# A change to a kernel

A Trainium2 kernel in raw Bass. Each change is traced through the code before it is run; then its result is given, and at the end why.

## The inputs

From the reference program:

~~~python
kernel_name = 'mk_seq_preln_d1_jaxref_r4_3ba65b'
~~~

The reference program's inputs, by name, type and shape:

~~~text
L0_attn_x: float32 [32, 512, 256]
L0_attn_Wq: float32 [256, 256]
L0_attn_bq: float32 [256]
L0_attn_Wk: float32 [256, 256]
L0_attn_bk: float32 [256]
L0_attn_Wv: float32 [256, 256]
L0_attn_bv: float32 [256]
L0_attn_Wo: float32 [256, 256]
L0_attn_bo: float32 [256]
L0_attn_W1: float32 [256, 1024]
L0_attn_b1: float32 [1024]
L0_attn_W2: float32 [1024, 256]
L0_attn_b2: float32 [256]
L0_attn_ln1_w: float32 [256]
L0_attn_ln1_b: float32 [256]
L0_attn_ln2_w: float32 [256]
L0_attn_ln2_b: float32 [256]
L0_ffn_tile_sigs: float32 [8, 32]
L0_ffn_W: float32 [8, 256, 256]
L0_ffn_b: float32 [8, 256]
~~~

## The kernel

This version passes the check below. Parts that the changes do not touch are left out, as marked.

~~~python
from contextlib import ExitStack
import math
import numpy as np
import concourse.bass as bass
from concourse import mybir
F32 = mybir.dt.float32
F32R = mybir.dt.float32r
I32 = mybir.dt.int32
U32 = mybir.dt.uint32
ALU = mybir.AluOpType
ACT = mybir.ActivationFunctionType
AX_X = mybir.AxisListType.X
P = 128
NB, L, D = 32, 512, 256
NT = L // P
KD = D // P
NH, HD = 16, 16
NPAIR = NH // 2
DFF = 1024
NM = DFF // P
NE, DPOS = 8, 32
# ... lines 22 to 25 left out
LOWEST = float(np.finfo(np.float32).min)
VW = HD + 1
MAX_AT = 6
SCORES_AT = ((0, 0), (0, 1), (0, 2), (0, 3), (1, 0))
# ... lines 30 to 43 stand in the diff
MAX_ROW = 3 * HD
def shape_constants():
    r = np.arange(P)
    parts = {}
    parts["ident"] = np.eye(P)
    q, k = r[:, None], r[None, :]
    parts["mask"] = np.concatenate([np.where(k >= q, 0.0, MASKED), np.where(k <= q, 0.0, MASKED)], 1)
    for name, stack, part in (("sel_qh", Q_STACK, "hi"), ("sel_ql", Q_STACK, "lo"),
# ... lines 52 to 59 left out
        parts[name] = m.reshape(P, -1)
    kcol = np.zeros((P, 1))
    for par in range(2):
        kcol[64 * par + MAX_ROW:64 * par + MAX_ROW + 2] = -1.0
    parts["minus_one_rows"] = kcol
# ... lines 65 to 73 stand in the diff
    div = np.exp((np.arange(0, DPOS, 2, dtype=np.float32) *
                  np.float32(-math.log(10000.0) / DPOS)).astype(np.float64)).astype(np.float32)
    ang = pos * div
    code = np.zeros((L, DPOS), np.float32)
    code[:, 0::2], code[:, 1::2] = np.sin(ang), np.cos(ang)
    codeT = np.zeros((P, L))
    codeT[:DPOS] = code.T
    parts["position_code"] = codeT
    at, cols = {}, 0
    for name, a in parts.items():
        at[name] = (cols, cols + a.shape[1])
        cols += a.shape[1]
    return np.ascontiguousarray(np.concatenate(list(parts.values()), 1).astype(np.float32)), at
def build(nc, x, Wq, bq, Wk, bk, Wv, bv, Wo, bo, W1, b1, W2, b2, ln1_w, ln1_b, ln2_w, ln2_b,
          sigs, We, be, consts, at, scratch, out):
    ctx = ExitStack()
    with ctx:
        def sb(name, shape, dt=F32):
            return ctx.enter_context(nc.sbuf_tensor(name, shape, dt))
        def sem(name):
            return ctx.enter_context(nc.semaphore(name))
        score_bank = [ctx.enter_context(nc.psum_tensor(f"score_bank{i}", [P, 512], F32)) for i in range(4)]
        ffn_bank = [ctx.enter_context(nc.psum_tensor(f"ffn_bank{i}", [P, 512], F32)) for i in range(2)]
        mix_bank = [ctx.enter_context(nc.psum_tensor(f"mix_bank{i}", [P, 512], F32)) for i in range(2)]
        input_bank = score_bank[0:2]
        select_bank = [score_bank[0:2] + ffn_bank, ffn_bank + score_bank[2:4]]
        ident = sb("ident", [P, P])
# ... lines 101 to 109 left out
        w2 = sb("w2", [P, NM, D])
# ... lines 111 to 116 left out
        x_in = sb("x_in", [P, NT, D])
# ... lines 118 to 123 left out
        nT_h = sb("nT_h", [P, KD, L], F32R)
        nT_l = sb("nT_l", [P, KD, L], F32R)
        qk_h = sb("qk_h", [P, 2, L], F32R)
        qk_l = sb("qk_l", [P, 2, L], F32R)
        q_pad = sb("q_pad", [P, NPAIR, 2, L], F32R)
        k_stack = sb("k_stack", [P, NPAIR, L], F32R)
        v_ones = sb("v_ones", [P, NT, NH * VW + HD])
        probs = sb("probs", [P, 4, 7 * 2 * P])
        ctxT = sb("ctxT", [P, 4, L])
        cn_h = sb("cn_h", [P, KD, L], F32R)
        cn_l = sb("cn_l", [P, KD, L], F32R)
# ... lines 135 to 143 left out
        mv2 = sb("mv2", [P, NT, 2])
        var1 = sb("var1", [P, 2, NT])
        scale1 = sb("scale1", [P, 2, NT])
        minus_mean1 = sb("minus_mean1", [P, NT])
# ... lines 148 to 161 stand in the diff
        wqkv_raw = staged[:, 0:KD * 3 * D].rearrange("p (k n) -> p k n", k=KD)
        wo_raw = staged[:, 1536:1536 + KD * D].rearrange("p (k n) -> p k n", k=KD)
        w1_raw = staged[:, 2048:2048 + KD * DFF].rearrange("p (k n) -> p k n", k=KD)
        route = staged[:, 4096:4096 + 1024]
        ncst = consts.shape[1]
        cst = stage2[:, 0:ncst]
        assert ncst <= NM * L
        def const(name):
            return cst[:, at[name][0]:at[name][1]]
        LEAD = 1
        loaded = sem("loaded")
        dve_step = sem("dve_step")
        pool_step = sem("pool_step")
        setup_mm = sem("setup_mm")
        setup_dve = sem("setup_dve")
        ready = sem("ready")
        PER = {}
        def counted(name, n):
            s = sem(name)
            PER[id(s)] = n
            return s
        x_loaded = counted("x_loaded", 16)
        x_used = counted("x_used", 1)
# ... lines 185 to 210 left out
        ctxq_ready = counted("ctxq_ready", NT)
# ... lines 212 to 221 left out
        n2Th_done = counted("n2Th_done", KD)
        n2Tl_done = counted("n2Tl_done", KD)
        up_ready = counted("up_ready", NM)
# ... lines 225 to 231 stand in the diff
        bn1_step = counted("bn1_step", NT)
        maxhi_step = counted("maxhi_step", 4)
# ... lines 234 to 237 left out
        sign_done = sem("sign_done")
        def until(eng, s, b, k):
            eng.wait_ge(s, b * PER[id(s)] + k)
        passed = {"DVE": sem("passed_by_dve"), "Pool": sem("passed_by_pool")}
# ... lines 242 to 254 stand in the diff
        p2_rstd = sem("p2_rstd")
# ... lines 256 to 283 stand in the diff
                                     .rearrange("p (c e) -> p c e", e=NE) for i in (0, 32, 64))
        r_small = route[:, at_small + 96:at_small + 108].rearrange("p (a c) -> p a c", c=NT)
# ... lines 286 to 293 stand in the diff
        def col(v, n):
# ... lines 295 to 302 stand in the diff
            sp.dma_start(x_in[:, :, :], x_rows[0]).then_inc(x_loaded, 16)
            sp.dma_start(cst, consts).then_inc(loaded, 16)
            sp.dma_start(wqkv_raw[:, :, 0:D], Wq.rearrange("(k p) n -> p k n", p=P)).then_inc(loaded, 16)
            sp.dma_start(wqkv_raw[:, :, D:2 * D], Wk.rearrange("(k p) n -> p k n", p=P)).then_inc(loaded, 16)
            sp.dma_start(wqkv_raw[:, :, 2 * D:], Wv.rearrange("(k p) n -> p k n", p=P)).then_inc(loaded, 16)
            sp.dma_start(wo_raw, Wo.rearrange("(k p) n -> p k n", p=P)).then_inc(loaded, 16)
            sp.dma_start(w1_raw, W1.rearrange("(k p) n -> p k n", p=P)).then_inc(loaded, 16)
            sp.dma_start(w2[:, :, :], W2.rearrange("(k p) n -> p k n", p=P)).then_inc(loaded, 16)
            sp.dma_start(qkv_bias[:, 0:2], col(bq, 2), allow_slow_non_contiguous=True).then_inc(loaded, 16)
            sp.dma_start(qkv_bias[:, 2:4], col(bk, 2), allow_slow_non_contiguous=True).then_inc(loaded, 16)
            sp.dma_start(qkv_bias[:, 4:6], col(bv, 2), allow_slow_non_contiguous=True).then_inc(loaded, 16)
            sp.dma_start(b1_col[:, :], col(b1, NM), allow_slow_non_contiguous=True).then_inc(loaded, 16)
            for i, v in enumerate((ln1_w, ln1_b, ln2_w, ln2_b)):
                sp.dma_start(ln_col[:, i, :], col(v, KD), allow_slow_non_contiguous=True).then_inc(loaded, 16)
            for row, v in ((bo_row, bo), (b2_row, b2)):
                sp.dma_start(row[:, :], v.partition_broadcast(P)).then_inc(loaded, 16)
            sp.dma_start(route[0:DPOS, 0:NE], sigs.rearrange("t p -> p t"), allow_slow_non_contiguous=True).then_inc(loaded, 16)
            sp.dma_start(ident[:, :], consts[:, at["ident"][0]:at["ident"][1]]).then_inc(loaded, 16)
            def attention(b, ahead):
                if ahead:
                    until(sp, x_used, b, 1)
                    sp.dma_start(x_in[:, :, :], x_rows[b + 1]).then_inc(x_loaded, 16)
                for half in range(2):
                    until(sp, maxT_done, b, half + 1)
                    for par in range(2):
                        for part in range(2):
                            row = 64 * par + MAX_ROW + part
                            src = 8 * par + 4 * part
                            sp.dma_start(
# ... lines 332 to 355 stand in the diff
            nc.gpsimd.memset(minus_half[:, :, :], -0.5).then_inc(pool_step, 1)
            nc.gpsimd.memset(eps_col[:, :], EPS).then_inc(pool_step, 1)
            nc.gpsimd.memset(all_ones[:, :].bitcast(F32), 1.0).then_inc(pool_step, 1)
            nc.gpsimd.memset(q_pad[:, :, :, :].bitcast(F32), 0.0).then_inc(pool_step, 1)
            pool.wait_ge(pool_step, 1)
            nc.gpsimd.memset(v_ones[:, :, 0:NH * VW].rearrange("p t (h w) -> p t h w", w=VW)[:, :, :, 0:1],
# ... lines 362 to 381 left out
            def norm2(c):
# ... lines 383 to 388 left out
                for t in range(NT):
                    nc.gpsimd.tensor_scalar(normed[:, t, :], x2[:, t, :], minus_mean2[:, t:t + 1], scale2[:, t:t + 1],
                                            ALU.add, ALU.mult).then_inc(n2_ready, 1)
            def residual2(c):
                until(pool, n2_ready, c, NT)
                apart(pool, "Pool")
                nc.gpsimd.tensor_tensor(x2[:, :, :], x2[:, :, :], x_b2[:, :, :], ALU.add).then_inc(residual_ready, 1)
            def residuals(b):
# ... lines 397 to 399 left out
                for t in range(NT):
                    nc.gpsimd.tensor_tensor(x_b2[:, t, :], x_in[:, t, :], b2_row[:, :], ALU.add)
                for t in range(NT):
                    last = nc.gpsimd.tensor_scalar(x1[:, t, :], x_in[:, t, :], minus_mean1[:, t:t + 1],
                                                   scale1[:, 0, t:t + 1], ALU.add, ALU.mult)
                last.then_inc(x_used, 1)
                until(pool, x_used, b, 1)
                apart(pool, "Pool")
# ... lines 408 to 413 stand in the diff
                    apart(pool, "Pool")
                    blocks = probs[:, p % 4, 0:12 * P].rearrange("p (a h q) -> p a h q", h=2, q=P)
                    same, after = blocks[:, :, 0, :], blocks[:, :, 1, :]
                    last = probs[:, p % 4, 12 * P:14 * P].rearrange("p (a q) -> p a q", q=P)
                    for part, n, sign in ((same, 6, 1), (last, 2, 1), (after, 6, -1)):
                        done = nc.gpsimd.affine_select(
                            out=part, in_=part, compare_op=ALU.is_ge, fill=0.0,
# ... lines 421 to 429 left out
            with pool.Fori(1, NB - 1) as b:
                norm2(b - 1)
# ... lines 432 to 475 stand in the diff
            nc.scalar.activation(route[0:DPOS, 8:16], route[0:DPOS, 0:NE], ACT.Sign).then_inc(sign_done, 1)
            act.wait_ge(ready, 2)
            def round_banks(c, ready_sem, banks, dst, done_sem):
                for k in range(KD):
                    until(act, ready_sem, c, k + 1)
                    nc.scalar.activation(dst[:, k, :], banks[k][:, :], ACT.Copy).then_inc(done_sem, 1)
            def qk_hi(b, g):
                for i in range(2):
                    until(act, qk_ready, b, 2 * g + i + 1)
                    nc.scalar.activation(qk_h[:, i, :], ffn_bank[i][:, :], ACT.Identity,
                                         bias=qkv_bias[:, 2 * i + g:2 * i + g + 1]).then_inc(qkh_done, 1)
            def values(b):
                for u in range(2):
                    until(act, v_ready, b, u + 1)
                    dst = v_ones[:, 2 * u:2 * u + 2, 0:NH * VW].rearrange("p t (h w) -> p t h w", w=VW)[:, :, :, 1:VW]
                    nc.scalar.activation(dst, ffn_bank[u][:, :].rearrange("p (t h d) -> p t h d", t=2, d=HD),
                                         ACT.Copy).then_inc(v_done, 1)
            def stacks_out(b, pairs):
                for p in pairs:
# ... lines 495 to 497 left out
                    nc.scalar.activation(q_pad[64:P, p, 1, :], bank[64:P, :], ACT.Copy).then_inc(qsel_done, 1)
                    if p in ACT_K:
                        until(act, sel_ready, b, 2 * p + 2)
                        nc.scalar.activation(k_stack[:, p, :], select_bank[p // 4][(2 * p + 1) % 4][:, :], ACT.Identity,
                                             bias=minus_one_rows[:, 0:1]).then_inc(ksel_by_act, 1)
            def gelu(c, m):
                until(act, up_ready, c, m + 1)
                nc.scalar.activation(hidden[:, m, :], ffn_bank[m % 2][:, :], ACT.Gelu_apprx_tanh,
                                     bias=b1_col[:, m:m + 1]).then_inc(gelu_done, 1)
            def max_out(b, half):
# ... lines 508 to 510 left out
                nc.scalar.activation(maxT[:, :], mix_bank[half][0:16, :], ACT.Copy).then_inc(maxT_done, 1)
            def exps(b, p):
                for kc in range(NT):
                    until(act, sT_ready, b, NT * p + kc + 1)
                    if kc == 0 and p >= 4 and p % 2 == 0:
                        until(act, ctx_ready, b, p // 2 - 1)
# ... lines 517 to 527 stand in the diff
                    values(b)
# ... lines 529 to 535 stand in the diff
                if c is not None:
                    round_banks(c, n2T_ready, mix_bank, cn_h, n2Th_done)
# ... lines 538 to 549 left out
                if ahead:
                    round_banks(b + 1, nT_ready, input_bank, nT_h, nTh_done)
            round_banks(0, nT_ready, input_bank, nT_h, nTh_done)
            iteration(0, None, True)
            with act.Fori(1, NB - 1) as b:
# ... lines 555 to 582 stand in the diff
            def link(ins):
                steps[0] += 1
                ins.then_inc(dve_step, 1)
                dve.wait_ge(dve_step, steps[0])
            def stats(b):
                until(dve, x_loaded, b, 16)
                for t in range(NT):
                    nc.vector.bn_stats(stats1[:, t, :], x_in[:, t, :]).then_inc(bn1_step, 1)
# ... lines 591 to 629 left out
            nc.vector.tensor_tensor(r_onehot, r_cand, spread(r_small[:, 1, :]), ALU.is_equal).then_inc(setup_dve, 1)
# ... lines 631 to 638 left out
            for e in range(NE - 1):
                link(nc.vector.tensor_tensor(r_start[:, e + 1:e + 2], r_start[:, e:e + 1], r_groups[:, e:e + 1],
                                             ALU.add))
            link(nc.vector.memset(r_gexp, 0.0))
            for e in range(1, NE):
                link(nc.vector.scalar_tensor_tensor(r_gexp, const("unit_iota"), r_start[:, e:e + 1], r_gexp,
                                                    ALU.is_ge, ALU.add))
            nc.vector.tensor_copy(unit_expert[:, :], r_gexp)
            link(nc.vector.tensor_scalar(r_start, r_start, float(SLOTS), None, ALU.mult))
# ... lines 648 to 653 stand in the diff
            link(nc.vector.tensor_copy(r_small[:, 1, :], r_int[:, NT:2 * NT]))
            link(nc.vector.scalar_tensor_tensor(r_small[:, 2, :], r_small[:, 1, :], -float(SLOTS), r_small[:, 0, :],
                                                ALU.mult, ALU.add))
            for c in range(NT):
                nc.vector.tensor_scalar(r_row[:, c, :], const("slot_of_row"), r_small[:, 2, c:c + 1], None,
                                        ALU.is_equal)
                last = nc.vector.tensor_scalar(r_group[:, c, :], const("unit_iota"), r_small[:, 1, c:c + 1],
                                               const("position_plus_1")[:, c:c + 1], ALU.is_equal, ALU.mult)
# ... lines 662 to 673 stand in the diff
                until(dve, hi_done, c, k + 1)
                nc.vector.tensor_tensor(lo[:, k, :], banks[k][:, :], hi[:, k, :].bitcast(F32), ALU.subtract)\
                    .then_inc(lo_done, 1)
            def rest_of_banks(c, banks, hi, hi_done, lo, lo_done):
                for k in range(KD):
                    rest_of_bank(c, k, banks, hi, hi_done, lo, lo_done)
            def normalise(c):
                for t in range(NT):
                    until(dve, ctxq_ready, c, t + 1)
                    heads = score_bank[t][:, :].rearrange("p (h w) -> p h w", w=32)
                    nc.vector.reciprocal(inv_sum[:, t, :].unsqueeze(2), heads[:, :, 0:1]).then_inc(inv_step, 1)
# ... lines 685 to 706 left out
            def aggregate2(c):
# ... lines 708 to 714 left out
                nc.vector.tensor_scalar(var2[:, :], mv2[:, :, 1], EPS, None, ALU.add).then_inc(mv2_ready, 1)
            def k_stack_of(b, p):
# ... lines 717 to 719 left out
                nc.vector.tensor_scalar(k_stack[:, p, :], select_bank[p // 4][(2 * p + 1) % 4][:, :],
                                        minus_one_rows[:, 0:1], None, ALU.add).then_inc(ksel_done, 1)
            def head_max(b, h):
                until(dve, s_ready, b, h + 1)
                apart(dve, "DVE")
                for t in range(NT):
                    bank = score_bank[2 * (h % 2) + t // 2]
                    c0 = 2 * P * (t % 2)
                    lo = P if t == 0 else 0
                    block_ = bank[:, c0 + lo:c0 + 2 * P]
                    last = nc.vector.tensor_tensor_reduce(
                        out=block_, in0=block_, in1=mask[:, lo:2 * P],
                        scale=1.0, scalar=LOWEST, op0=ALU.add, op1=ALU.max, accum_out=row_max[:, t, h:h + 1])
                last.then_inc(max_done, 1)
            def max_split(b, half):
# ... lines 735 to 738 left out
                for par in range(2):
                    until(dve, maxhi_step, b, 2 * half + par + 1)
                    hi = max_hi[:, :, half, par, :].bitcast(F32)
# ... lines 742 to 745 left out
            def outputs(c, u):
                if u == 0:
                    until(dve, residual_ready, c, 1)
                    dve.wait_ge(y_free, LEAD + c)
                until(dve, down_ready, c, u + 1)
                nc.vector.tensor_tensor(y[:, 2 * u:2 * u + 2, :].rearrange("p t d -> p (t d)"),
                                        ffn_bank[u][:, :],
                                        x2[:, 2 * u:2 * u + 2, :].rearrange("p t d -> p (t d)"), ALU.add)\
                    .then_inc(y_done, 1)
# ... lines 755 to 775 stand in the diff
                    qk_lo(b, 0, 1)
                if c is not None:
                    normalise(c)
                if c is not None:
                    rest_of_banks(c, mix_bank, cn_h, cTh_done, cn_l, cTl_done)
# ... lines 781 to 788 left out
                    after_attention(c, 1)
                    aggregate2(c)
# ... lines 791 to 797 stand in the diff
                    qk_lo(b, 1, 1)
                    head_max(b, 1)
# ... lines 800 to 822 left out
                if b is not None:
                    save_ctx(b, 2)
                    if ahead:
                        rest_of_banks(b + 1, input_bank, nT_h, nTh_done, nT_l, nTl_done)
                    save_ctx(b, 3)
            rest_of_banks(0, input_bank, nT_h, nTh_done, nT_l, nTl_done)
            iteration(0, None, True)
            with dve.Fori(1, NB - 1) as b:
# ... lines 831 to 841 stand in the diff
                    dve.wait_ge(p2_bn, m * RUN + (j + 1))
                    apart(dve, "DVE")
# ... lines 844 to 866 stand in the diff
                    nc.vector.tensor_tensor(
                        rows_out[i % 2][:, 2 * u:2 * u + 2, :].rearrange("p t d -> p (t d)"),
# ... lines 869 to 890 stand in the diff
            pe.wait_ge(loaded, 16 * NLOAD)
            for m in range(6):
                for k in range(KD):
                    mm(score_bank[0][:, m:m + 1], wqkv_raw[:, k, P * m:P * m + P], ln_col[:, 1, k:k + 1],
# ... lines 895 to 922 left out
            def split_product(out, pairs):
                terms = [(a[0], a[2]) for a in pairs] + [(a[1], a[2]) for a in pairs] + [(a[0], a[3]) for a in pairs]
# ... lines 925 to 938 left out
            def context_to_rows(c):
                until(pe, ctx_saved, c, 4)
                for t in range(NT):
# ... lines 942 to 944 left out
                    last.then_inc(ctxq_ready, 1)
# ... lines 946 to 1003 left out
            def scores(b, h, c):
# ... lines 1005 to 1013 left out
                for t in range(NT):
                    bank = score_bank[2 * (h % 2) + t // 2]
                    c0 = 2 * P * (t % 2)
                    lo = P if t == 0 else 0
# ... lines 1018 to 1068 left out
            def context(b, g):
# ... lines 1070 to 1074 left out
                for kc in range(NT):
                    n = 2 * P if kc < NT - 1 else P
                    for j in range(4):
                        slot = 2 * (g % 2) + j // 2
                        r0 = 4 * P * kc + n * (j % 2)
                        last = mm(mix_bank[g % 2][32 * j:32 * j + 32, P * kc:P * kc + n],
                                  v_ones[:, kc, VW * (4 * g + j):VW * (4 * g + j) + 32],
                                  probs[:, slot, r0:r0 + n], start=kc == 0, stop=kc == NT - 1,
# ... lines 1083 to 1089 stand in the diff
                    if e >= 4:
                        pe.wait_ge(p2_weights, e - 3)
# ... lines 1092 to 1098 stand in the diff
                    project_qk(b, 0)
                if c is not None:
                    context_to_rows(c)
# ... lines 1102 to 1156 left out
            with pe.Fori(1, NB - 1) as b:
                iteration(b, b - 1, True)
            iteration(NB - 1, NB - 2, False)
# ... lines 1160 to 1188 stand in the diff
        "L0_ffn_tile_sigs", "L0_ffn_W", "L0_ffn_b"]
def kernel(**inputs):
    import concourse.bacc as bacc
# ... lines 1192 to 1194 left out
    for name in _INS:
        a = np.ascontiguousarray(inputs[name])
        arrays[f"in_{name}"] = a
        args.append(nc.dram_tensor(f"in_{name}", a.shape, mybir.dt.from_np(a.dtype), kind="ExternalInput").ap())
# ... lines 1199 to 1205 stand in the diff
    return r.results[0]["out_rows"].reshape(NB, L, D)
~~~

## The check

Each version is built for the chip and then run in the instruction-level simulator with its race detector on. The run must end, and the outputs must be finite and agree with the reference within bounds. A version can fail by a data race, a semaphore race, a deadlock, NaN or inf, wrong values, a read of memory that it has not written, or a refusal by the build. The simulator fills memory that was never written with NaN and refuses most reads of bytes that still belong to an earlier tile.

## Change 1, to the kernel above

~~~diff
--- before.py
+++ after.py
@@ -30,14 +30,13 @@
 STATS_AT = 5
 DOWN_AT = (0, 0, 1, 2, 2, 4, 6, 7)
 ACT_K = (4,)
-SLOTS = 16
-QUADS = P // SLOTS
-RUN = NB // QUADS
-assert RUN == NT
+SLOTS = 4
+RUN = 4
 DEPTH = 8
-AHEAD = 4
-NUNIT = -(-((L + NE * (SLOTS - 1)) // SLOTS) // DEPTH) * DEPTH
-NCOL = NUNIT + 2 * DEPTH
+NUNIT = -(-(-(-(L + NE * (SLOTS - 1)) // SLOTS)) // RUN)
+NCOL = (NUNIT + DEPTH) * RUN
+TAIL = NUNIT % DEPTH
+assert SLOTS * NB == P
 EMPTY = float(1 << 20)
 Q_STACK = ("hi", "lo", "hi")
 K_STACK = ("hi", "hi", "lo")
@@ -65,9 +64,8 @@
     parts["before"] = (q < k).astype(np.float32)
     parts["ones"] = np.ones((P, P))
     parts["unit_iota"] = np.broadcast_to(np.arange(NCOL), (P, NCOL))
-    parts["slot_of_row"] = np.broadcast_to(r // QUADS, (P, P))
-    parts["first_run"] = (r % QUADS - QUADS)[:, None]
-    parts["first_row"] = (L * RUN * (r % QUADS))[:, None] + L * np.arange(RUN)[None, :] - 1
+    parts["slot_of_row"] = np.broadcast_to(r // NB, (P, P))
+    parts["first_row"] = (L * (r % NB) - 1)[:, None]
     parts["position_plus_1"] = r[:, None] + P * np.arange(NT)[None, :] + 1
     parts["expert_rank"] = np.broadcast_to(NE - np.arange(NE), (P, NT, NE)).reshape(P, -1)
     pos = np.arange(L, dtype=np.float32)[:, None]
@@ -148,14 +146,14 @@
         minus_mean2 = sb("minus_mean2", [P, NT])
         var2 = sb("var2", [P, NT])
         scale2 = sb("scale2", [P, NT])
-        row_index = sb("row_index", [P, NCOL, 1 + RUN], I32)
-        gather_rows = sb("gather_rows", [P, DEPTH], I32)
+        row_index = sb("row_index", [P, NCOL], I32)
         scatter_rows = sb("scatter_rows", [P, 2, RUN], I32)
+        y_rows = sb("y_rows", [P, NT], I32)
         unit_expert = sb("unit_expert", [P, NCOL], I32)
-        unit_scale = sb("unit_scale", [P, 2, NT])
-        unit_std = sb("unit_std", [P, 2, NT])
+        unit_scale = sb("unit_scale", [P, RUN, NT])
+        unit_std = sb("unit_std", [P, RUN, NT])
         eps_col = sb("eps_col", [P, 1])
-        unit_shift = sb("unit_shift", [P, 2, NT])
+        unit_shift = sb("unit_shift", [P, RUN, NT])
         assert NH * VW + HD >= (NH - 1) * VW + 32
         staged = probs[:, :, :].rearrange("p a b -> p (a b)")
         stage2 = hidden[:, :, :].rearrange("p a b -> p (a b)")
@@ -225,7 +223,8 @@
         gelu_done = counted("gelu_done", NM)
         down_ready = counted("down_ready", 2)
         y_done = counted("y_done", 2)
-        y_stored = counted("y_stored", 16)
+        y_stored = counted("y_stored", 16 * NT)
+        y_rows_step = counted("y_rows_step", 1)
         y_free = sem("y_free")
         inv_step = counted("inv_step", NT)
         bn2_step = counted("bn2_step", NT)
@@ -242,13 +241,14 @@
         def apart(eng, name):
             eng.sem_inc(passed[name], 1)
         p2_zeroed = sem("p2_zeroed")
+        slots_zeroed = counted("slots_zeroed", 16)
         p2_raw = sem("p2_raw")
+        p2_bias_raw = sem("p2_bias_raw")
         p2_tr = sem("p2_tr")
-        p2_hi = sem("p2_hi")
         p2_bias = sem("p2_bias")
+        p2_bias_ready = sem("p2_bias_ready")
         p2_weights = sem("p2_weights")
-        p2_gather_rows = sem("p2_gather_rows")
-        p2_gather = [sem(f"p2_gather{i}") for i in range(DEPTH)]
+        p2_load = [sem(f"p2_load{i}") for i in range(DEPTH)]
         p2_bn = sem("p2_bn")
         p2_mv = sem("p2_mv")
         p2_std = sem("p2_std")
@@ -256,28 +256,39 @@
         p2_scale = sem("p2_scale")
         p2_norm = sem("p2_norm")
         p2_nT = sem("p2_nT")
-        p2_nTh = sem("p2_nTh")
-        p2_nTl = sem("p2_nTl")
+        p2_copied = sem("p2_copied")
         p2_y = sem("p2_y")
         p2_scatter_rows = sem("p2_scatter_rows")
         p2_out = sem("p2_out")
+        P2_LEAD = 4
         p2_scatter = [sem(f"p2_scatter{i}") for i in range(2)]
         HL = NE * KD * D
-        we_raw = staged[:, 0:HL].rearrange("p (e o d) -> p e o d", e=NE, o=KD)
-        pads = q_pad[:, :, :, :].rearrange("p a b c -> p (a b c)")
-        we_h = pads[:, 0:HL].rearrange("p (e k o) -> p e k o", e=NE, k=KD)
-        we_l = pads[:, HL:2 * HL].rearrange("p (e k o) -> p e k o", e=NE, k=KD)
+        def pair_of_experts(v):
+            return v.rearrange("p (e o d) -> p e o d", e=2, o=KD)
+        we_raw = [pair_of_experts(v) for v in (
+            v_ones[:, :, :].rearrange("p a b -> p (a b)")[:, 0:2 * KD * D],
+            staged[:, HL + NE * D:HL + NE * D + 2 * KD * D],
+            x_in[:, :, :].rearrange("p t d -> p (t d)"),
+            ctxT[:, :, :].rearrange("p a b -> p (a b)")[:, 0:2 * KD * D])]
+        we_T = staged[:, 0:HL]
+        we_of = we_T.rearrange("p (e k o) -> p e k o", e=NE, k=KD)
         bias_parts = k_stack[:, :, :].rearrange("p a b -> p (a b)")[:, 0:NE * D]
         bias_of = bias_parts.rearrange("p (e o) -> p e o", e=NE)
         bias_raw = staged[:, HL:HL + NE * D]
         BIAS_LO = 32
         all_ones = sb("all_ones", [P, P], F32R)
-        rows_in = [(stage2, staged)[i // AHEAD][:, RUN * D * (i % AHEAD):RUN * D * (i % AHEAD + 1)]
-                   .rearrange("p (j d) -> p j d", j=RUN) for i in range(DEPTH)]
+        unit_cols = RUN * D
+        spare = ctxT[:, :, :].rearrange("p a b -> p (a b)")
+        rows_in = [v.rearrange("p (j d) -> p j d", j=RUN) for v in
+                   [stage2[:, unit_cols * i:unit_cols * (i + 1)] for i in range(4)] +
+                   [spare[:, 0:unit_cols], spare[:, unit_cols:2 * unit_cols],
+                    x_in[:, :, :].rearrange("p t d -> p (t d)"), staged[:, HL + NE * D:HL + NE * D + unit_cols]]]
+        assert len(rows_in) == DEPTH
         rows_out = [y, x2]
         unit_normed = [normed, x1]
         p2_banks = [ffn_bank, score_bank[0:2]]
-        p2_T = [(nT_h, nT_l), (cn_h, cn_l)]
+        p2_T = [w2[:, 4 * i:4 * i + 4, :].rearrange("p m d -> p (m d)").rearrange("p (k c) -> p k c", k=KD)
+                for i in range(2)]
         b_wide = route[:, 16:16 + KD * P].rearrange("p (k n) -> p k n", k=KD)
         at_small = 16 + KD * P
         r_score, r_cand, r_onehot = (route[:, at_small + i:at_small + i + NT * NE]
@@ -286,8 +297,8 @@
         r_groups = route[:, at_small + 108:at_small + 116]
         r_start = route[:, at_small + 116:at_small + 124]
         r_gexp = route[:, at_small + 124:at_small + 124 + NCOL]
-        r_tmp = route[:, at_small + 272:at_small + 272 + NCOL]
-        assert NCOL <= 128
+        r_tmp = route[:, at_small + 300:at_small + 300 + NCOL]
+        assert 124 + NCOL <= 300 and at_small + 300 + NCOL <= 1024
         r_int = sb("r_int", [P, 8], I32)
         r_row = staged[:, 5120:5120 + NT * P].rearrange("p (c n) -> p c n", c=NT)
         r_group = staged[:, 5632:5632 + NT * NCOL].rearrange("p (c n) -> p c n", c=NT)
@@ -295,8 +306,10 @@
             return v.rearrange("(m p) -> p m", p=P)
         NLOAD = 19
         x_rows = x.rearrange("b (t p) d -> b p t d", p=P)
-        y_rows = scratch.rearrange("(t p) (b d) -> b p t d", t=NT, b=NB)
-        scratch_runs = scratch.rearrange("l (q r) -> (l q) r", q=QUADS)
+        scratch_rows = scratch.rearrange("a (b d) -> (a b) d", b=NB)
+        batch_slots = scratch.rearrange("a (b d) -> b a d", b=NB)
+        zero_row = consts[DPOS:DPOS + 1, at["position_code"][0]:at["position_code"][0] + D]
+        unit_rows = scratch.rearrange("(m j a) (b d) -> m (a b) j d", j=RUN, a=SLOTS, b=NB)
         block = ctx.enter_context(nc.Block())
         @block.sync
         def _(sp):
@@ -332,24 +345,47 @@
                                 q_pad[row:row + 1, 4 * half:4 * half + 4, par, :].bitcast(F32),
                                 maxT[src:src + 4, :],
                             ).then_inc(max_rows[half], 16)
-            def finish(c):
-                until(sp, y_done, c, 2)
-                sp.dma_start(y_rows[c], y[:, :, :]).then_inc(y_stored, 16)
-                until(sp, y_stored, c, 16)
+            def zero_slots(b):
+                nslots = NUNIT * RUN * SLOTS
+                sp.dma_start(batch_slots[b, 0:nslots], zero_row.broadcast_to([nslots, D])).then_inc(slots_zeroed, 16)
+            def finish(c, more):
+                until(sp, y_stored, c, 16 * NT)
                 sp.sem_inc(y_free, 1)
+                if more:
+                    zero_slots(c + 1)
             sp.sem_inc(y_free, LEAD)
             attention(0, True)
+            zero_slots(0)
             with sp.Fori(1, NB - 1) as b:
                 attention(b, True)
-                finish(b - 1)
+                finish(b - 1, True)
             attention(NB - 1, False)
-            finish(NB - 2)
+            finish(NB - 2, True)
             until(sp, ctx_ready, NB - 1, 4)
-            sp.dma_start(staged[:, 0:HL].rearrange("p (e o d) -> p e o d", e=NE, o=KD),
-                         We.rearrange("e (o p) d -> p e o d", p=P)).then_inc(p2_raw, 16)
+            until(sp, x_used, NB - 1, 1)
+            for i in range(3):
+                sp.dma_start(we_raw[i], We[2 * i:2 * i + 2].rearrange("e (o p) d -> p e o d", p=P))\
+                    .then_inc(p2_raw, 16)
             for part in (0, BIAS_LO):
-                sp.dma_start(bias_raw[part:part + 1, :], be.rearrange("(a e) o -> a (e o)", a=1)).then_inc(p2_raw, 16)
-            finish(NB - 1)
+                sp.dma_start(bias_raw[part:part + 1, :], be.rearrange("(a e) o -> a (e o)", a=1))\
+                    .then_inc(p2_bias_raw, 16)
+            until(sp, ctxq_ready, NB - 1, NT)
+            sp.dma_start(we_raw[3], We[6:8].rearrange("e (o p) d -> p e o d", p=P)).then_inc(p2_raw, 16)
+            finish(NB - 1, False)
+            sp.wait_ge(p2_tr, NE)
+            def load_unit(m, i):
+                sp.dma_start(rows_in[i], unit_rows[m]).then_inc(p2_load[i], 16)
+            for m in range(DEPTH):
+                load_unit(m, m)
+            with sp.Fori(DEPTH, NUNIT - TAIL, DEPTH) as n0:
+                for i in range(DEPTH):
+                    sp.wait_ge(p2_out, 2 * n0 + (2 * (i - DEPTH) + P2_LEAD + 2))
+                    load_unit(n0 + i, i)
+            for i in range(TAIL):
+                sp.wait_ge(p2_out, 2 * (NUNIT - TAIL + i - DEPTH) + P2_LEAD + 2)
+                load_unit(NUNIT - TAIL + i, i)
+            for i in range(DEPTH):
+                sp.wait_ge(p2_load[i], 16 * (NUNIT // DEPTH + (1 if i < TAIL else 0)))
         @block.gpsimd
         def _(pool):
             nc.gpsimd.memset(v_ones[:, :, :], 0.0).then_inc(pool_step, 1)
@@ -408,6 +444,21 @@
                 for t in range(NT):
                     last = nc.gpsimd.tensor_tensor(x1[:, t, :], x1[:, t, :], bo_row[:, :], ALU.add)
                 last.then_inc(x1_ready, 1)
+            def next_rows(c):
+                pool.wait_ge(y_free, LEAD + c)
+                apart(pool, "Pool")
+                nc.gpsimd.tensor_scalar(y_rows[:, :], y_rows[:, :], 1.0, None, ALU.add).then_inc(y_rows_step, 1)
+            def store(c):
+                until(pool, y_rows_step, c, 1)
+                apart(pool, "Pool")
+                until(pool, y_done, c, 2)
+                apart(pool, "Pool")
+                until(pool, slots_zeroed, c, 16)
+                apart(pool, "Pool")
+                for t in range(NT):
+                    nc.gpsimd.indirect_dma_start(
+                        scratch_rows, bass.IndirectOffsetOnAxis(ap=y_rows[:, t:t + 1].bitcast(U32), axis=0),
+                        y[:, t, :], None, bounds_check=NUNIT * RUN * SLOTS * NB - 1, oob_is_err=False).then_inc(y_stored, 16)
             def masks(b):
                 for p in range(NPAIR):
                     until(pool, exp_done, b, NT * (p + 1))
@@ -432,44 +483,37 @@
                 residual2(b - 1)
                 residuals(b)
                 norm1(b + 1)
+                next_rows(b - 1)
                 masks(b)
+                store(b - 1)
             norm2(NB - 2)
             residual2(NB - 2)
             residuals(NB - 1)
+            next_rows(NB - 2)
             masks(NB - 1)
+            store(NB - 2)
             nc.gpsimd.memset(bias_parts.bitcast(F32), 0.0).then_inc(p2_zeroed, 1)
             norm2(NB - 1)
             residual2(NB - 1)
-            def gather(m, i):
-                pool.wait_ge(p2_gather_rows, m + 1)
-                apart(pool, "Pool")
-                nc.gpsimd.indirect_dma_start(
-                    rows_in[i].rearrange("p j d -> p (j d)"), None, scratch_runs,
-                    bass.IndirectOffsetOnAxis(ap=gather_rows[:, i:i + 1].bitcast(U32), axis=0),
-                    bounds_check=L * QUADS - 1, oob_is_err=False).then_inc(p2_gather[i], 16)
+            next_rows(NB - 1)
+            store(NB - 1)
             def scatter(n, i):
                 pool.wait_ge(p2_scatter_rows, n + 1)
                 apart(pool, "Pool")
-                pool.wait_ge(p2_out, 2 * n + 2)
+                pool.wait_ge(p2_out, 2 * n + (P2_LEAD + 2))
                 apart(pool, "Pool")
                 for j in range(RUN):
                     nc.gpsimd.indirect_dma_start(
                         out, bass.IndirectOffsetOnAxis(ap=scatter_rows[:, i % 2, j:j + 1].bitcast(U32), axis=0),
                         rows_out[i % 2][:, j, :], None,
                         bounds_check=NB * L - 1, oob_is_err=False).then_inc(p2_scatter[i % 2], 16)
-            until(pool, y_stored, NB - 1, 16)
-            for m in range(AHEAD):
-                gather(m, m)
-            pool.wait_ge(p2_tr, NE)
-            apart(pool, "Pool")
-            with pool.Fori(0, NUNIT, DEPTH) as n0:
+            with pool.Fori(0, NUNIT - TAIL, DEPTH) as n0:
                 for i in range(DEPTH):
-                    gather(n0 + (i + AHEAD), (i + AHEAD) % DEPTH)
                     scatter(n0 + i, i)
+            for i in range(TAIL):
+                scatter(NUNIT - TAIL + i, i)
             for i in range(2):
                 pool.wait_ge(p2_scatter[i], 16 * RUN * (NUNIT // 2))
-            for i in range(DEPTH):
-                pool.wait_ge(p2_gather[i], 16 * (NUNIT // DEPTH + (1 if i < AHEAD else 0)))
         @block.scalar
         def _(act):
             act.wait_ge(loaded, 16 * NLOAD)
@@ -517,11 +561,11 @@
                     n = 4 * P if kc < NT - 1 else 2 * P
                     nc.scalar.activation(probs[:, p % 4, 4 * P * kc:4 * P * kc + n], score_bank[kc][:, 0:n],
                                          ACT.Exp, scale=SCALE).then_inc(exp_done, 1)
-            def weights_hi():
+            def weights_out():
                 for i in range(NE):
                     act.wait_ge(p2_tr, i + 1)
-                    dst = we_h.rearrange("p e k o -> p (e k o)")[:, 512 * i:512 * i + 512]
-                    nc.scalar.activation(dst, score_bank[i % 4][:, :], ACT.Copy).then_inc(p2_hi, 1)
+                    nc.scalar.activation(we_T[:, KD * D * i:KD * D * i + KD * D], score_bank[i % 4][:, :], ACT.Copy)\
+                        .then_inc(p2_weights, 1)
             def iteration(b, c, ahead):
                 if b is not None:
                     qk_hi(b, 0)
@@ -529,7 +573,7 @@
                 if c is not None:
                     round_banks(c, cT_ready, mix_bank, cn_h, cTh_done)
                 if b is None:
-                    weights_hi()
+                    weights_out()
                 if b is not None:
                     stacks_out(b, range(0, 4))
                     qk_hi(b, 1)
@@ -555,28 +599,42 @@
                 iteration(b, b - 1, True)
             iteration(NB - 1, NB - 2, False)
             iteration(None, NB - 1, False)
+            def unit_sqrt(m, i):
+                act.wait_ge(p2_mv, m + 1)
+                nc.scalar.activation(unit_std[:, i % RUN, :], mv2[:, :, 1], ACT.Sqrt, bias=eps_col[:, :])\
+                    .then_inc(p2_std, 1)
             def unit_norm(m, i):
-                act.wait_ge(p2_mv, m + 1)
-                nc.scalar.activation(unit_std[:, i % 2, :], mv2[:, :, 1], ACT.Sqrt, bias=eps_col[:, :])\
-                    .then_inc(p2_std, 1)
                 act.wait_ge(p2_scale, m + 1)
                 if not (isinstance(m, int) and m < 2):
                     act.wait_ge(p2_nT, (m - 1) * KD)
                 for j in range(RUN):
                     last = nc.scalar.activation(unit_normed[i % 2][:, j, :], rows_in[i % DEPTH][:, j, :], ACT.Identity,
-                                                bias=unit_shift[:, i % 2, j:j + 1], scale=unit_scale[:, i % 2, j:j + 1])
+                                                bias=unit_shift[:, i % RUN, j:j + 1],
+                                                scale=unit_scale[:, i % RUN, j:j + 1])
                 last.then_inc(p2_norm, 1)
-            def unit_hi(m, i):
+            def unit_copy(m, i):
                 for k in range(KD):
                     act.wait_ge(p2_nT, m * KD + (k + 1))
-                    nc.scalar.activation(p2_T[i % 2][0][:, k, :], mix_bank[k][:, :], ACT.Copy).then_inc(p2_nTh, 1)
+                    nc.scalar.activation(p2_T[i % 2][:, k, :], mix_bank[k][:, :], ACT.Copy)\
+                        .then_inc(p2_copied, 1)
+            def unit_act(n, i, left):
+                if left > 1:
+                    unit_copy(n + 1, i + 1)
+                if left > 3:
+                    unit_sqrt(n + 3, i + 3)
+                if left > 2:
+                    unit_norm(n + 2, i + 2)
+            unit_sqrt(0, 0)
+            unit_sqrt(1, 1)
             unit_norm(0, 0)
+            unit_sqrt(2, 2)
             unit_norm(1, 1)
-            unit_hi(0, 0)
-            with act.Fori(0, NUNIT, DEPTH) as n0:
+            unit_copy(0, 0)
+            with act.Fori(0, NUNIT - TAIL - DEPTH, DEPTH) as n0:
                 for i in range(DEPTH):
-                    unit_hi(n0 + (i + 1), i + 1)
-                    unit_norm(n0 + (i + 2), i + 2)
+                    unit_act(n0 + i, i, DEPTH)
+            for n in range(NUNIT - TAIL - DEPTH, NUNIT):
+                unit_act(n, n % DEPTH, NUNIT - n)
         @block.vector
         def _(dve):
             steps = [0]
@@ -648,6 +706,7 @@
             link(nc.vector.tensor_tensor(r_score, r_score, r_start.unsqueeze(1).broadcast_to([P, NT, NE]), ALU.add))
             link(nc.vector.tensor_tensor(r_score, r_score, r_onehot, ALU.mult))
             link(nc.vector.tensor_reduce(r_small[:, 0, :], r_score, AX_X, ALU.add))
+            nc.vector.tensor_scalar(y_rows[:, :], r_small[:, 0, :], float(NB), -1.0, ALU.mult, ALU.add)
             link(nc.vector.tensor_copy(r_int[:, 0:NT], r_small[:, 0, :]))
             link(nc.vector.tensor_scalar(r_int[:, NT:2 * NT], r_int[:, 0:NT], SLOTS.bit_length() - 1, None,
                                          ALU.arith_shift_right))
@@ -662,12 +721,8 @@
             last.then_inc(setup_dve, 1)
             dve.wait_ge(setup_mm, 4)
             nc.vector.tensor_scalar(r_gexp, score_bank[2][:, 0:NCOL], 0.0, EMPTY, ALU.is_equal, ALU.mult)
-            link(nc.vector.tensor_scalar(r_tmp, score_bank[2][:, 0:NCOL], float(QUADS), const("first_run"),
-                                         ALU.mult, ALU.add))
-            link(nc.vector.tensor_tensor(row_index[:, :, 0], r_gexp, r_tmp, ALU.add))
-            for j in range(RUN):
-                link(nc.vector.scalar_tensor_tensor(row_index[:, :, 1 + j], score_bank[2][:, 0:NCOL],
-                                                    const("first_row")[:, j:j + 1], r_gexp, ALU.add, ALU.add))
+            link(nc.vector.tensor_scalar(r_tmp, score_bank[2][:, 0:NCOL], const("first_row"), None, ALU.add))
+            link(nc.vector.tensor_tensor(row_index[:, :], r_gexp, r_tmp, ALU.add))
             nc.vector.memset(max_parts[:, :, :, :, :, :], 0.0).then_inc(ready, 1)
             dve.wait_ge(ready, 2)
             def rest_of_bank(c, k, banks, hi, hi_done, lo, lo_done):
@@ -755,21 +810,15 @@
             def save_ctx(b, g):
                 until(dve, ctx_ready, b, g + 1)
                 nc.vector.tensor_copy(ctxT[:, g, :], mix_bank[g % 2][:, :]).then_inc(ctx_saved, 1)
-            def weights_lo():
-                dve.wait_ge(p2_raw, 48)
+            def bias_rows():
+                dve.wait_ge(p2_bias_raw, 32)
                 dve.wait_ge(p2_zeroed, 1)
                 for part in (0, BIAS_LO):
                     nc.vector.tensor_copy(bias_parts[part:part + 1, :], bias_raw[part:part + 1, :]).then_inc(p2_bias, 1)
                 dve.wait_ge(p2_bias, 2)
                 lo_row = slice(BIAS_LO, BIAS_LO + 1)
                 nc.vector.tensor_tensor(bias_parts[lo_row, :], bias_raw[lo_row, :], bias_parts[lo_row, :].bitcast(F32),
-                                        ALU.subtract)
-                for i in range(NE):
-                    dve.wait_ge(p2_hi, i + 1)
-                    part = slice(KD * D * i, KD * D * i + KD * D)
-                    nc.vector.tensor_tensor(we_l.rearrange("p e k o -> p (e k o)")[:, part], score_bank[i % 4][:, :],
-                                            we_h.rearrange("p e k o -> p (e k o)")[:, part].bitcast(F32),
-                                            ALU.subtract).then_inc(p2_weights, 1)
+                                        ALU.subtract).then_inc(p2_bias_ready, 1)
             def iteration(b, c, ahead):
                 if b is not None:
                     qk_lo(b, 0, 0)
@@ -791,7 +840,7 @@
                 if b is not None:
                     k_stack_of(b, 3)
                 else:
-                    weights_lo()
+                    bias_rows()
                 if b is not None:
                     head_max(b, 0)
                     qk_lo(b, 1, 0)
@@ -831,11 +880,8 @@
                 iteration(b, b - 1, True)
             iteration(NB - 1, NB - 2, False)
             iteration(None, NB - 1, False)
-            def gather_table(m, i):
-                nc.vector.tensor_copy(gather_rows[:, i % DEPTH:i % DEPTH + 1], row_index[:, bass.ds(m, 1), 0])\
-                    .then_inc(p2_gather_rows, 1)
             def row_stats(m, i, n0):
-                dve.wait_ge(p2_gather[i % DEPTH], n0 * (16 // DEPTH) + 16 * (i // DEPTH + 1))
+                dve.wait_ge(p2_load[i % DEPTH], n0 * (16 // DEPTH) + 16 * (i // DEPTH + 1))
                 for j in range(RUN):
                     nc.vector.bn_stats(stats2[:, j, :], rows_in[i % DEPTH][:, j, :]).then_inc(p2_bn, 1)
                 for j in range(RUN):
@@ -844,23 +890,18 @@
                     last = nc.vector.bn_aggr(mv2[:, j, :], stats2[:, j, :])
                 last.then_inc(p2_mv, 1)
             def scale_shift(m, i):
-                if not (isinstance(m, int) and m < 2):
-                    dve.wait_ge(p2_norm, m - 1)
+                if not (isinstance(m, int) and m < RUN):
+                    dve.wait_ge(p2_norm, m - (RUN - 1))
                 dve.wait_ge(p2_std, m + 1)
-                scale, shift = unit_scale[:, i % 2, :], unit_shift[:, i % 2, :]
-                nc.vector.reciprocal(scale, unit_std[:, i % 2, :]).then_inc(p2_rstd, 1)
+                scale, shift = unit_scale[:, i % RUN, :], unit_shift[:, i % RUN, :]
+                nc.vector.reciprocal(scale, unit_std[:, i % RUN, :]).then_inc(p2_rstd, 1)
                 dve.wait_ge(p2_rstd, m + 1)
                 nc.vector.scalar_tensor_tensor(shift, mv2[:, :, 0], -1.0, scale, ALU.mult, ALU.mult)\
                     .then_inc(p2_scale, 1)
-            def unit_lo(m, i):
-                for k in range(KD):
-                    dve.wait_ge(p2_nTh, m * KD + (k + 1))
-                    nc.vector.tensor_tensor(p2_T[i % 2][1][:, k, :], mix_bank[k][:, :],
-                                            p2_T[i % 2][0][:, k, :].bitcast(F32), ALU.subtract).then_inc(p2_nTl, 1)
             def unit_out(n, i, n0):
                 if not (isinstance(n, int) and n < 2):
                     dve.wait_ge(p2_scatter[i % 2], n0 * (16 * RUN // 2) + 16 * RUN * (i // 2))
-                nc.vector.tensor_copy(scatter_rows[:, i % 2, :], row_index[:, bass.ds(n, 1), 1:1 + RUN])\
+                nc.vector.tensor_copy(scatter_rows[:, i % 2, :], row_index[:, bass.ds(n * RUN, RUN)])\
                     .then_inc(p2_scatter_rows, 1)
                 for u in range(2):
                     dve.wait_ge(p2_y, 2 * n + (u + 1))
@@ -869,22 +910,22 @@
                         p2_banks[i % 2][u][:, :],
                         rows_in[i % DEPTH][:, 2 * u:2 * u + 2, :].rearrange("p t d -> p (t d)"), ALU.add)\
                         .then_inc(p2_out, 1)
-            def units(n0):
-                for i in range(DEPTH):
-                    gather_table(n0 + (i + AHEAD), i + AHEAD)
-                    row_stats(n0 + (i + 2), i + 2, n0)
-                    unit_lo(n0 + (i + 1), i + 1)
-                    scale_shift(n0 + (i + 2), i + 2)
+            def units(n0, left):
+                for i in range(min(DEPTH, left)):
+                    if left - i > 3:
+                        row_stats(n0 + (i + 3), i + 3, n0)
                     unit_out(n0 + i, i, n0)
-            for m in range(AHEAD):
-                gather_table(m, m)
-            for m in range(2):
+                    if left - i > 3:
+                        scale_shift(n0 + (i + 3), i + 3)
+            dve.sem_inc(p2_out, P2_LEAD)
+            for m in range(3):
                 row_stats(m, m, 0)
                 scale_shift(m, m)
-            unit_lo(0, 0)
-            units(0)
-            with dve.Fori(DEPTH, NUNIT, DEPTH) as n0:
-                units(n0)
+            units(0, NUNIT)
+            with dve.Fori(DEPTH, NUNIT - TAIL - DEPTH, DEPTH) as n0:
+                units(n0, NUNIT)
+            units(NUNIT - TAIL - DEPTH, TAIL + DEPTH)
+            units(NUNIT - TAIL, TAIL)
         @block.tensor
         def _(pe):
             mm = nc.tensor.matmul
@@ -1083,7 +1124,7 @@
                                   skip_group_check=True)
                 last.then_inc(ctx_ready, 1)
             def weights():
-                pe.wait_ge(p2_raw, 48)
+                pe.wait_ge(p2_raw, 16 * 4)
                 for e in range(NE):
                     if e == 2:
                         until(pe, x2_done, NB - 1, 2)
@@ -1092,7 +1133,7 @@
                     for k in range(KD):
                         for o in range(KD):
                             last = nc.tensor.transpose(score_bank[e % 4][:, D * k + P * o:D * k + P * o + P],
-                                                       we_raw[:, e, o, P * k:P * k + P], ident[:, :])
+                                                       we_raw[e // 2][:, e % 2, o, P * k:P * k + P], ident[:, :])
                     last.then_inc(p2_tr, 1)
             def iteration(b, c, ahead):
                 if b is not None:
@@ -1160,29 +1201,34 @@
             iteration(None, NB - 1, False)
             def unit_transposes(m, i):
                 if not (isinstance(m, int) and m == 0):
-                    pe.wait_ge(p2_nTl, m * KD)
+                    pe.wait_ge(p2_copied, m * KD)
                 pe.wait_ge(p2_norm, m + 1)
                 transpose_rows(unit_normed[i % 2], mix_bank, p2_nT)
             def unit_products(n, i):
-                pe.wait_ge(p2_nTl, n * KD + KD)
-                hi, lo = p2_T[i % 2]
-                e = pe.value_load(unit_expert[0:1, bass.ds(n, 1)], min_val=0, max_val=NE - 1)
+                pe.wait_ge(p2_copied, n * KD + KD)
+                pe.wait_ge(p2_out, 2 * n + (P2_LEAD - 2))
+                nT = p2_T[i % 2]
                 for j in range(RUN):
+                    e = pe.value_load(unit_expert[0:1, bass.ds(n * RUN + j, 1)], min_val=0, max_val=NE - 1)
                     dst = p2_banks[i % 2][j // 2][:, D * (j % 2):D * (j % 2) + D]
-                    c = slice(P * j, P * j + P)
-                    terms = [(a[:, k, c], w[:, bass.ds(e, 1), k, :]) for a, w in ((hi, we_h), (lo, we_h), (hi, we_l))
-                             for k in range(KD)]
-                    terms.append((all_ones[:, :], bias_of[:, bass.ds(e, 1), :]))
-                    for t, (lhsT, rhs) in enumerate(terms):
-                        last = mm(dst, lhsT, rhs, start=t == 0, stop=t == len(terms) - 1)
+                    mm(dst, all_ones[:, :], bias_of[:, bass.ds(e, 1), :], start=True, stop=False)
+                    for k in range(KD):
+                        last = mm(dst, nT[:, k, P * j:P * j + P], we_of[:, bass.ds(e, 1), k, :],
+                                  start=False, stop=k == KD - 1)
                     if j % 2:
                         last.then_inc(p2_y, 1)
             pe.wait_ge(p2_weights, NE)
+            pe.wait_ge(p2_bias_ready, 1)
             unit_transposes(0, 0)
-            with pe.Fori(0, NUNIT, DEPTH) as n0:
+            with pe.Fori(0, NUNIT - TAIL, DEPTH) as n0:
                 for i in range(DEPTH):
                     unit_transposes(n0 + (i + 1), i + 1)
                     unit_products(n0 + i, i)
+            for i in range(TAIL):
+                n = NUNIT - TAIL + i
+                if n + 1 < NUNIT:
+                    unit_transposes(n + 1, i + 1)
+                unit_products(n, i)
 _INS = ["L0_attn_x", "L0_attn_Wq", "L0_attn_bq", "L0_attn_Wk", "L0_attn_bk", "L0_attn_Wv", "L0_attn_bv",
         "L0_attn_Wo", "L0_attn_bo", "L0_attn_W1", "L0_attn_b1", "L0_attn_W2", "L0_attn_b2",
         "L0_attn_ln1_w", "L0_attn_ln1_b", "L0_attn_ln2_w", "L0_attn_ln2_b",
@@ -1199,7 +1245,7 @@
     consts, at = shape_constants()
     arrays["shape_constants"] = consts
     cst = nc.dram_tensor("shape_constants", consts.shape, F32, kind="ExternalInput").ap()
-    scratch = nc.dram_tensor("attended", (L, NB * D), F32, kind="Internal").ap()
+    scratch = nc.dram_tensor("attended", (NCOL * SLOTS, NB * D), F32, kind="Internal").ap()
     out = nc.dram_tensor("out_rows", (NB * L, D), F32, kind="ExternalOutput").ap()
     build(nc, *args, cst, at, scratch, out)
     r = run_bass_kernel_spmd(nc, [arrays], core_ids=[0])
~~~

### Trace

1. The hunks in order.
- Constants: SLOTS 4, RUN 4, new NUNIT, NCOL and TAIL; `first_row` becomes one column.
- Tables: `row_index` [P,NCOL], new `y_rows`, four-deep `unit_*`.
- Semaphores: `y_stored` 64 per batch; new `y_rows_step`, `slots_zeroed`, `p2_bias_raw`, `p2_bias_ready`, `p2_load`, `p2_copied`.
- Buffers: `we_raw` in v_ones, staged, x_in, ctxT; `we_T` in staged; eight `rows_in`; `p2_T` in w2.
- Setup offsets: `r_tmp` moves. DRAM views of scratch change.
- SP: zeroes slots, loads weights, loads units. Pool: `next_rows`, `store`, direct scatter loop.
- ACT: `weights_out`, `unit_sqrt`, `unit_copy`. DVE: `y_rows`, `bias_rows`, new pipeline.
- PE: 64 on `p2_raw`, fp32 products, one expert per j. Scratch grows.

2. Sizes. (512+24)/4 = 134 groups, so NUNIT = ceil(134/4) = 34, TAIL = 2, NCOL = 42*4 = 168. `r_gexp` spans route 396..564 and `r_tmp` 572..740, inside 1024. `r_group` spans staged 5632..6304, inside 7168. `score_bank[2][:, 0:168]` fits a bank. The selector widths in cst are left out; `assert ncst <= NM * L` guards them, and growth is about 110 columns. SBUF grows by roughly 80 bytes: -1120-32+672+16+448+96. No sum is needed.

3. Do the row mappings agree? `y_rows` = slot*32 - 1, and `next_rows(0)` makes it slot*32. `scratch_rows` is "(a b) d", so row slot*32+b is right. A unit load takes "(m j a) (b d) -> m (a b) j d": partition a*32+b, group 4m+j. `slot_of_row` is r//32, and `first_row` is 512*(r%32)-1 added to position+1, giving b*512+position in out. Empty slots gain 1048576, above the bound 16383, so they are dropped. The arithmetic shift is by 2. Values stay below 2^24, so fp32 ALU arithmetic is exact, as the Trainium skill's VectorE page requires.

4. Are padded slots ever unwritten? `zero_slots(b)` writes rows 0..543 of column b from `consts[32:33]` in position_code, where `codeT[:DPOS]` leaves zeros and 256 of 512 columns are used. Units 0..33 read exactly rows 0..543. Batch 0 is zeroed after `attention(0, True)`, batches 1..31 by `finish(c, more)` for c up to 30. Nothing unwritten is loaded.

5. Is zeroing ordered with stores? `store(c)` waits `until(pool, slots_zeroed, c, 16)`. Only one zeroing is in flight, because the next follows `until(sp, y_stored, c, 16 * NT)`, and 4 indirect DMAs at 16 give 64. Unit loads follow `finish(NB - 1, False)`. That closes DRAM ordering; the four stores target distinct slots.

6. Can Pool's `y_rows` update overtake a DMA reading it? `next_rows(c)` waits y_free >= 1+c, meaning finish(0..c-1) ran, so store(c-1) landed. The update is visible through `until(pool, y_rows_step, c, 1)`. For b=1: y_free 1 holds at once; the setup write of `y_rows` precedes DVE statistics that `norm2(0)` needs. At c=31, y_free 32 comes from finish(30), whose store(30) precedes on Pool. No cycle: store(b-1) needs y_done(b-1), which DVE produces in iteration b without Pool's next iteration.

7. Weight staging. v_ones holds 1152 >= 1024 columns and is free at `ctx_ready` 4. staged 6144..7168 is exactly the tail of probs. x_in waits `x_used` NB-1. ctxT waits `ctxq_ready`. Could PE's 64 on `p2_raw` deadlock? The fourth DMA needs `context_to_rows(NB-1)`, printed at the start of PE's iteration; the call of `weights()` is left out, while ACT's partner follows `round_banks(c, cT_ready...)`, a stage that consumes the context rows. Before it SP needs finish(30), satisfied by Pool's store(30) ahead of the memset. Bank reuse: `pe.wait_ge(p2_weights, e - 3)` with ACT incrementing after its copy of e-4. Correct.

8. Overwrites by `we_T` (staged 0..4096): ACT writes after `p2_tr`, which PE raises after its context reads. bias_raw 4096..6144 is disjoint. DVE's bias rows wait 32 on their own semaphore and `p2_zeroed`; PE waits `p2_bias_ready`. Loads wait `p2_tr` 8, so raw weights are consumed before rows_in[4], [6], [7] land. Hidden is free since y_stored implies down products.

9. `p2_out` with lead 4. PE unit n waits 2n+2: unit 0 wants 2, unit 1 wants 4, unit 2 wants 6, meaning unit 0's two adds, which used the same banks. Scatter n waits 2n+6, all of units 0..n. Load 8 waits 2*8-16+6 = 6, unit 0 out. Tail load 32 waits 2*24+6 = 54, unit 24 out. One producer, DVE, issues the lead first, so no second increment can stand in.

10. Pipeline by hand. DVE: row_stats/scale_shift 0,1,2, then per n: stats n+3, out n, scale n+3. ACT: sqrt0, sqrt1, norm0, sqrt2, norm1, copy0, then copy n+1, sqrt n+3, norm n+2. At n=0: PE transposes 1 needs p2_copied 2 and p2_norm 2, both from the ACT preamble; products 0 follow; DVE out 0 gets p2_y 1 and 2; scale 3 needs sqrt3, which ACT reaches after copy1. Is mv2, a single buffer, safe against ACT's read? scale_shift(m) waits `p2_std` m+1 before stats of m+1 overwrite it. Scale slot m%4 is reused after `p2_norm` >= m-3. No cycle.

11. Middle and end. DVE: units 0..7, Fori 8,16, then units(24,10) with stats up to 24+9 = 33, then units(32,2) without stats. ACT: Fori 0,8,16, then 24..33 with left 10..1; last sqrt 33 at n=30, norm 33 at 31, copy 33 at 32. PE: loop to 31 also transposes 32; the tail transposes 33. Load waits: unit 11 at n0=8,i=3 is 16+16 = 32 on load 3; unit 33 (n0=24,i=9) is 48+32 = 80 on load 1, its fifth. Scatter wait at n=32 is 1024 = 16 units of 64; final 64*17 = 1088. All match.

12. p2_T in w2: two [P,2,512] halves of 1024 columns. Its last PE reads precede unit 0's transposes, and `unit_copy` waits `p2_nT`. Slot reuse: copy n+1 waits transposes n+1, issued after products n-1; MATMULs complete in program order per the Trainium skill's TensorE page.

13. PSUM groups. Group j starts with the bias matmul, `start=True`; the odd j clears the bank's bits only after the even j has finished, and the PSUM page says bits, not data, are cleared. The lhsT/rhs pairs are F32R with F32R and F32 with F32; the Trainium skill does not say that mixed passes in a group are refused. Four `value_load` results per unit have short lives.

14. Weighing. No fault found. The riskiest new access is the scratch traffic, zero, store, then load, closed by `until(sp, y_stored, c, 16 * NT)` and `until(pool, slots_zeroed, c, 16)`. Residual doubt lies in left-out lines and in builder rules for the broadcast and dynamic indices. The forecast is a pass.

Verdict before the run: it passes the check (chance of passing: 82 in 100).

### Result

The version passed the check. It also gave the right result on a Trainium2 chip.

## Why change 1 passed

A near version failed with a semaphore race:

~~~text
SemaphoreRace: Pool (I-565) waits for semaphore $167 slots_zeroed >= 496, which can be met by SP (I-119) (incremented it to 496) and also by SP (I-140) (incremented it to 512): on hardware the wait may pass after either.
~~~

From that version to this one:

~~~diff
--- before.py
+++ after.py
@@ -346,16 +346,20 @@
                                 maxT[src:src + 4, :],
                             ).then_inc(max_rows[half], 16)
+            def zero_slots(b):
                 nslots = NUNIT * RUN * SLOTS
                 sp.dma_start(batch_slots[b, 0:nslots], zero_row.broadcast_to([nslots, D])).then_inc(slots_zeroed, 16)
-            def finish(c):
+            def finish(c, more):
                 until(sp, y_stored, c, 16 * NT)
                 sp.sem_inc(y_free, 1)
+                if more:
+                    zero_slots(c + 1)
             sp.sem_inc(y_free, LEAD)
             attention(0, True)
+            zero_slots(0)
             with sp.Fori(1, NB - 1) as b:
                 attention(b, True)
-                finish(b - 1)
+                finish(b - 1, True)
             attention(NB - 1, False)
-            finish(NB - 2)
+            finish(NB - 2, True)
             until(sp, ctx_ready, NB - 1, 4)
             until(sp, x_used, NB - 1, 1)
@@ -368,5 +372,5 @@
             until(sp, ctxq_ready, NB - 1, NT)
             sp.dma_start(we_raw[3], We[6:8].rearrange("e (o p) d -> p e o d", p=P)).then_inc(p2_raw, 16)
-            finish(NB - 1)
+            finish(NB - 1, False)
             sp.wait_ge(p2_tr, NE)
             def load_unit(m, i):
~~~

The place most easily broken is the semaphore `slots_zeroed`, which all 32 zeroing DMAs share. `store(c)` waits for 16c + 16 on it.

Here `finish(c, more)` calls `zero_slots(c + 1)` only after `until(sp, y_stored, c, 16 * NT)`. Those 64 increments come from the four scatters that Pool issues after passing its wait for zeroing c. So zeroing c has landed, and its wait has been passed, before zeroing c+1 is issued. Batch 0 has its own `zero_slots(0)`.

The near version had the same `dma_start` without `def zero_slots(b)`, by its indentation inside `attention(b, ahead)`. `attention(NB - 1, False)` stands before `finish(NB - 2)`, so zeroing 31 was issued while nothing required zeroing 30 to have met its wait. The message fits: 496 = 16·31 is the wait of `store(30)`; I-119 raises the count to 496 (likely the loop's DMA at b = 30) and I-140 to 512 (likely that of batch 31).

The rule is in the message and in the DMA skill page: when two DMAs in flight share one semaphore, increments of the later can fill the earlier one's count. On a chip Pool could then scatter rows of batch 30 that a late zero write erases; the near version's chip behaviour is not run.

The trace in hindsight. Step 5 decided it: "Only one zeroing is in flight" names both the property and the line, `until(sp, y_stored, c, 16 * NT)`, that the near version lacked between zeroing c and zeroing c+1. Step 14 ranked the same traffic as riskiest. The recount agrees: NUNIT 34, NCOL 168, 544 slots, load wait 80 for unit 33, final scatter count 1088.

Step 2 left the selector widths open, step 7 guessed where `weights()` is called, and step 13 left mixed passes in one accumulation group open. The passing build, simulator run and chip run settle these for this version.

To carry over. When a change adds a DMA per iteration that increments one shared semaphore, check that each issue follows something that proves either that the previous wait on that semaphore was passed or that the increments it counts have all arrived, especially where the DMA's place in a loop is chosen.
